# A change to a kernel

A Trainium2 kernel in raw Bass. Each change is traced through the code before it is run; then its result is given, and at the end why.

## The inputs

From the reference program:

~~~python
kernel_name = 'mk_perceiver_d1_seqx_r4_b5f8c8'
~~~

The reference program's inputs, by name, type and shape:

~~~text
x: float32 [64, 32, 256]
ctx_768: float32 [64, 257, 192]
L0_xattn_Wq: float32 [256, 256]
L0_xattn_bq: float32 [256]
L0_xattn_Wk: float32 [192, 256]
L0_xattn_bk: float32 [256]
L0_xattn_Wv: float32 [192, 256]
L0_xattn_bv: float32 [256]
L0_xattn_Wo: float32 [256, 256]
L0_xattn_bo: float32 [256]
L0_attn_W: float32 [256, 256]
L0_attn_proj: float32 [256]
L0_attn_concat_w: float32 [256, 512]
L0_attn_concat_b: float32 [256]
L0_ffn_Wg: float32 [8, 256]
L0_ffn_W1: float32 [8, 1024, 256]
L0_ffn_b1: float32 [8, 1024]
L0_ffn_Wo: float32 [256, 512]
L0_ffn_bo: float32 [256]
~~~

## The kernel

This version passes the check below. Parts that the changes do not touch are left out, as marked.

~~~python
from contextlib import ExitStack
import numpy as np
import concourse.bass as bass
from concourse import mybir
ALU = mybir.AluOpType
ACT = mybir.ActivationFunctionType
AX = mybir.AxisListType
F32 = mybir.dt.float32
F32R = mybir.dt.float32r
F16 = mybir.dt.float16
I32 = mybir.dt.int32
T, NQ, C, CK, NK = 64, 32, 256, 192, 257
# ... lines 13 to 15 left out
NTILE = NT // 128
# ... lines 17 to 19 left out
E, HF = 8, 512
# ... lines 21 to 33 left out
C_ONE = 498
# ... lines 35 to 37 left out
C_END = 659
# ... lines 39 to 67 left out
def build(nc, d, out, vx_d, w1_d, y_d, g_d):
    ctx = ExitStack()
    with ctx:
        def sem(name):
            return ctx.enter_context(nc.semaphore(name))
        S4 = ctx.enter_context(nc.psum_tensor("scores", [128, 4, 512], F32))
        B = [S4[:, i, :] for i in range(4)]
        B += [ctx.enter_context(nc.psum_tensor(f"bank{i}", [128, 512], F32)) for i in range(4, 8)]
        top = [0]
        def area(start, end):
            top[0] = [BASE + int(start * KB), BASE + int(end * KB)]
        def put(name, shape, dt=F32):
            size = 2 if dt == F16 else 4
            for n in shape[1:]:
                size *= n
            size = -(-size // 32) * 32
            at, end = top[0]
            assert at + size <= end, (name, at + size - end)
            top[0][0] += size
            return nc.alloc_sbuf_tensor_at(name, shape, dt, offset=at)
        area(0, 27)
        cst = put("cst", [128, C_END])
        xb = put("xb", [128, NTILE, C])
# ... lines 91 to 93 left out
        mv = put("mv", [128, NTILE, 2])
        rs = put("rs", [128, NTILE])
        epw = put("epw", [128, 2, NTILE])
        WgT = put("WgT", [128, 2, E])
        gl = put("gl", [128, NTILE, E])
        g8 = put("g8", [128, NTILE, E])
# ... lines 100 to 103 left out
        gs = put("gs", [128, 4, NTILE])
        cmb = put("cmb", [128, 2, NTILE])
# ... lines 106 to 154 left out
        s_cl = sem("s_cl")
# ... lines 156 to 204 left out
        uses = [(("t", 0, k), s_t0e, k + 1) for k in range(2)] + [(("q", 0, m), s_qe, m + 1) for m in range(2)]
# ... lines 206 to 224 left out
        with nc.Block() as block:
            @block.sync
            def _(sp):
# ... lines 228 to 232 left out
                sp.dma_start(cst[:, :], d["cst"]).then_inc(s_c, 16)
# ... lines 234 to 277 left out
                for j in range(3, NPAIR):
# ... lines 279 to 296 left out
                    if j == 22:
                        sp.wait_ge(s_t0, 8)
                        sp.dma_start(xb[0:64, :, :], xbd[0]).then_inc(s_xb, 16)
                        sp.dma_start(xb[64:128, :, :], xbd[1]).then_inc(s_xb, 16)
            @block.gpsimd
            def _(g):
                g.memset(epw[:, 0, :], EPS).then_inc(s_ep, 1)
                g.memset(epw[:, 1, :], -0.5).then_inc(s_ep, 1)
                g.memset(vx[:, :, :, 32:33], 1.0).then_inc(s_v1, 1)
                g.memset(Vs[:, :, :, :, 32:33], 1.0).then_inc(s_v1, 1)
                def rstd(c):
# ... lines 308 to 311 left out
                    g.tensor_tensor(rs[:, k], mv[:, k, 1], epw[:, 0, k], ALU.add).then_inc(s_ep, 1)
                    g.wait_ge(s_ep, 3 + c)
                    g.tensor_tensor(rs[:, k], rs[:, k], epw[:, 1, k], ALU.pow).then_inc(s_rs, 1)
                    g.wait_ge(s_rs, c + 1)
                def wlow(n, h):
# ... lines 317 to 319 left out
                    g.tensor_tensor(lo[:, c], wA[:, n % 2, c], hi[:, c].bitcast(F32), ALU.subtract).then_inc(s_wsd, 1)
                    g.wait_ge(s_wsd, 2 * n + h + 1)
                rstd(0)
                def split(j, n):
# ... lines 324 to 336 left out
                    else:
                        g.wait_ge(s_lo, 2 * j + 1)
                        g.tensor_tensor(hA[64:128, b, 1, :, :], cx[64:128, b, 1, :, :],
                                        hA[64:128, b, 1, :, :].bitcast(F32), ALU.subtract).then_inc(s_lo, 1)
# ... lines 341 to 372 left out
                for i in range(T + 2):
# ... lines 374 to 388 left out
                    if i % 2 and 0 <= q < 2 * E:
                        g.wait_ge(w_h, q + 1)
                        g.tensor_tensor(whl[q % 2][:, 1, :], wst[q % 2][:, :], whl[q % 2][:, 0, :].bitcast(F32),
                                        ALU.subtract).then_inc(w_l, 1)
# ... lines 393 to 400 left out
                    if 47 <= i < 47 + NTILE:
                        m = i - 47
                        g.tensor_tensor(xb[:, m, :], xb[:, m, :], base[:, :], ALU.add).then_inc(s_xbb, 1)
                        g.wait_ge(s_xbb, m + 1)
            @block.vector
            def _(v):
                def stats(c):
# ... lines 408 to 410 left out
                    for n in range(4 * c, 4 * c + 4):
                        v.wait_ge(s_st, n + 1)
                        v.bn_aggr(mv[:, n, :], st[:, n, :]).then_inc(s_mv, 1)
                def xnorm(c):
                    v.wait_ge(s_mv, 4 * c + 4)
                    v.wait_ge(s_rs, c + 1)
                    for n in range(4 * c, 4 * c + 4):
                        v.tensor_scalar(xa[:, n, :], xa[:, n, :], mv[:, n, 0:1], rs[:, n:n + 1],
                                        ALU.subtract, ALU.mult).then_inc(s_xn, 1)
                def qevac(c):
                    for m in range(2):
                        v.wait_ge(s_q, 2 * c + m + 1)
                        v.tensor_scalar(qT[:, m, 512 * c:512 * c + 512], held("q", c, m)[:, :], bcol[:, m:m + 1], 0.25,
                                        ALU.add, ALU.mult).then_inc(s_qe, 1)
# ... lines 425 to 430 left out
                v.tensor_tensor(wL[:, :, :], wA[:, :, :], wH[:, :, :].bitcast(F32), ALU.subtract).then_inc(s_wl, 1)
# ... lines 432 to 436 left out
                v.tensor_tensor(base[:, :], B[1][:, 0:C], bcc[:, 0, :], ALU.add).then_inc(s_basee, 1)
                def clip(i, p):
# ... lines 439 to 442 left out
                    v.tensor_scalar(Pm[:, i % 2, 2 * p:2 * p + 2, :], S4[:, 2 * p:2 * p + 2, 0:NK], -CLAMP, CLAMP,
                                    ALU.max, ALU.min).then_inc(s_cl, 1)
                def negmax(i, p):
                    v.wait_ge(s_cl, 2 * i + p + 1)
# ... lines 447 to 454 left out
                def total(i):
# ... lines 456 to 459 left out
                    v.tensor_tensor(Os[:, i % 2, :, :].rearrange("p a b -> p (a b)"), pO[:, 0:4 * VC],
                                    tm[:, i % 2, :, :].rearrange("p a b -> p (a b)"), ALU.add).then_inc(s_oa, 1)
                def recip(i):
                    v.wait_ge(s_oa, i + 1)
                    v.reciprocal(rc[:, i % 2, :], Os[:, i % 2, :, 32]).then_inc(s_rc, 1)
# ... lines 465 to 468 left out
                def bias_rows():
# ... lines 470 to 473 left out
                    v.tensor_tensor(bt[:, :], bcc[:, 1, :], bR[:, 0:C].bitcast(F32), ALU.subtract).then_inc(s_br, 1)
# ... lines 475 to 478 left out
                    v.scalar_tensor_tensor(out=bR[:, 0:C], in0=bt[:, :], scalar=ident[:, 1:2],
                                           in1=bR[:, C:2 * C].bitcast(F32), op0=ALU.mult, op1=ALU.add).then_inc(s_br, 1)
# ... lines 481 to 505 left out
            def _(a):
# ... lines 507 to 570 left out
            def _(t):
                t.wait_ge(s_c, 48)
                def take(*key):
                    n = spot[key]
                    if n >= 3:
                        _, s, val = uses[n - 3]
                        t.wait_ge(s, val)
                    return B[4 + n % 3]
# ... lines 579 to 612 left out
                def scores(i):
                    t.wait_ge(s_qb, i + 1)
                    t.wait_ge(s_ke, 2 * i + 2)
                    if i:
                        t.wait_ge(s_cl, 2 * i)
                    for g in range(4):
                        r = slice(32 * g, 32 * g + 32)
                        for m in range(2):
                            mm = t.matmul(B[g][64 * m:64 * m + 64, 0:NKP], QF[r, i % 2, m, :], kT[r, i % 2, m, :],
                                          start=True, stop=True, skip_group_check=True)
                        if g % 2:
                            mm.then_inc(s_s, 1)
                def transp(i, p):
                    b = take("p", i, p)
# ... lines 627 to 632 left out
                def weigh(i):
# ... lines 634 to 638 left out
                    first = True
                    for p in range(2):
                        t.wait_ge(s_pte[p], i + 1)
                        for gg in range(2):
                            g = 2 * p + gg
                            for c in range(2):
                                for h in range(2):
                                    r = slice(64 * h, 64 * h + 64)
                                    mm = t.matmul(pO[r, VC * g:VC * g + VC], PT[:, i % 2, p, 2 * gg + c, r],
                                                  Vs[:, i % 4, c, 4 * h + g, :], start=first, stop=(c == 1),
# ... lines 649 to 658 stand in the diff
                                      start=True, stop=True, skip_group_check=True)
                    return mm
                qturn(0)
                qproj(0)
                t.wait_ge(s_w, 16 * 6)
                t.wait_ge(s_w3, 16 * 5)
                for k in range(2):
                    K = 128 - 64 * k
                    mm = t.matmul(B[0][0:T, 0:C], c256[0:K, k, :], wA[0:K, k, C:2 * C], start=(k == 0), stop=(k == 1))
                mm.then_inc(s_vx, 1)
                for k in range(2):
                    mm = t.matmul(B[1][:, 0:C], bcol[:, 4 + k:5 + k].broadcast_to([128, 128]), Wo[:, k, :],
# ... lines 671 to 701 left out
        xn = put("xn", [128, 4, C])
# ... lines 703 to 708 left out
        yn = put("yn", [128, 4, C])
        gh = put("gh", [128, 2, 512])
        nb = put("nb", [128, 2, NTILE])
        u_y = sem("u_y")
        u_x = sem("u_x")
        u_st = sem("u_st")
        u_mv = sem("u_mv")
        u_r = sem("u_r")
        u_rs = sem("u_rs")
        u_xn = sem("u_xn")
# ... lines 719 to 734 left out
        u_o = sem("u_o")
        u_z = sem("u_z")
# ... lines 737 to 740 left out
        f_mv = sem("f_mv")
        f_r = sem("f_r")
        f_rs = sem("f_rs")
        f_yn = sem("f_yn")
        f_yd = sem("f_yd")
        f_t = sem("f_t")
        f_hi = sem("f_hi")
        f_g = sem("f_g")
# ... lines 749 to 761 stand in the diff
                uses += [(("h", c, m), u_he, 2 * c + m + 1) for m in range(2)]
            if k < 4:
# ... lines 764 to 782 stand in the diff
                sp.wait_ge(s_ote, T)
                def load_expert(e):
# ... lines 785 to 791 stand in the diff
                    sp.wait_ge(w_s[p], 128)
                for e in range(5):
                    load_expert(e)
                sp.wait_ge(u_y, 8)
                load_expert(5)
                for c in range(3):
                    store_y(c)
                sp.wait_ge(u_o, 8)
# ... lines 800 to 806 stand in the diff
                t.wait_ge(s_w2, 48)
                t.wait_ge(s_wsd, 6)
                t.wait_ge(s_br, 5)
                def take(*key):
                    n = place[key]
                    if n >= 8:
                        _, s, val = uses[n - 8]
                        t.wait_ge(s, val)
                    return B[n % 8]
                def attended(c):
                    for h in range(2):
                        b = take("y", c, h)
                        for jj in range(2):
                            j = 4 * c + 2 * h + jj
                            for m in range(2):
                                mm = t.matmul(b[:, C * jj:C * jj + C], OT[:, m, 128 * j:128 * j + 128], Wo[:, m, :],
                                              start=(m == 0), stop=(m == 1))
                        mm.then_inc(u_y, 1)
                def hidden(c):
                    t.wait_ge(u_tl, 2 * c + 2)
                    for m in range(2):
                        b = take("h", c, m)
                        e = 0
                        for h in range(2):
                            s = slice(128 * m, 128 * m + 128)
                            for w, x in ((0, xTh), (1, xTh), (0, xTl)):
                                mm = t.matmul(b[:, :], WaR[:, w, h, s], x[:, c % 2, h, :], start=(e == 0), stop=(e == 5))
                                e += 1
                        mm.then_inc(u_h, 1)
                def turned(c):
# ... lines 837 to 843 stand in the diff
                    b = take("s", c)
                    for h in range(2):
                        t.wait_ge(u_he, 2 * c + h + 1)
                        for r in range(2):
                            mm = t.matmul(b[64 * r:64 * r + 64, 0:256].rearrange("p (j s) -> p j s", s=64),
                                          bcol[:, 6 + h:7 + h].broadcast_to([128, 64]),
                                          hp[:, h, :].rearrange("p (j r s) -> p j r s", r=2, s=64)[:, :, r, :],
                                          start=(h == 0), stop=(h == 1), skip_group_check=True)
                    mm.then_inc(u_sc, 1)
                def products(c):
                    for h in range(2):
                        b = take("Y", c, h)
                        e = 0
                        for jj in range(2):
                            s = slice(256 * h + 128 * jj, 256 * h + 128 * jj + 128)
                            for i in range(2):
                                for x, w in ((xTh, 0), (xTh, 1), (xTl, 0)):
                                    mm = t.matmul(b[:, C * jj:C * jj + C], x[:, c % 2, i, s], WcR[:, w, i, C:2 * C],
                                                  start=(e == 0), stop=(e == 11), skip_group_check=True)
                                    e += 1
                        mm.then_inc(u_yp, 1)
                def direct(c):
                    for h in range(2):
                        b = take("ay", c, h)
                        t.matmul(b[:, :], oneR[:, :], bR[:, :], start=True, stop=False, skip_group_check=True)
                        for jj in range(2):
                            s = slice(256 * h + 128 * jj, 256 * h + 128 * jj + 128)
                            for i in range(2):
# ... lines 872 to 883 stand in the diff
                        b = bank("ay", c, h)
                        for jj in range(2):
                            j = 2 * h + jj
# ... lines 887 to 907 stand in the diff
                        hidden(c)
                    if k < 4:
# ... lines 910 to 923 stand in the diff
                def link(ins):
                    cnt[0] += 1
                    ins.then_inc(u_ch, 1)
                    v.wait_ge(u_ch, cnt[0])
                def bc(ap):
                    return ap.unsqueeze(2).broadcast_to([128, 4, E])
                def first(c):
                    for h in range(2):
                        v.wait_ge(u_y, 2 * c + h + 1)
                        j = 4 * c + 2 * h
                        v.tensor_tensor(xb[:, j:j + 2, :], bank("y", c, h)[:, :].rearrange("p (a c) -> p a c", a=2),
                                        xb[:, j:j + 2, :], ALU.add).then_inc(u_x, 1)
                    for j in range(4):
                        v.wait_ge(u_x, 2 * c + j // 2 + 1)
                        v.bn_stats(st[:, 4 * c + j, :], xb[:, 4 * c + j, :]).then_inc(u_st, 1)
                    for j in range(4 * c, 4 * c + 4):
                        v.wait_ge(u_st, j + 1)
                        v.bn_aggr(mv[:, j, :], st[:, j, :]).then_inc(u_mv, 1)
                def lowered(c):
                    if c >= 2:
                        v.wait_ge(u_o, 2 * (c - 1))
                    for h in range(2):
# ... lines 946 to 953 stand in the diff
                    v.wait_ge(u_sc, c + 1)
                    if c:
                        v.wait_ge(u_a, 2 * c)
                    v.tensor_tensor(L[:, :, :], bank("s", c)[:, 0:256].rearrange("p (j s) -> p j s", s=64),
                                    cst[:, C_MN:C_MN + 64].unsqueeze(1).broadcast_to([128, 4, 64]), ALU.add
                                    ).then_inc(u_l, 1)
                    v.wait_ge(u_l, c + 1)
                    v.tensor_reduce(sm[:, 0, :], L[:, :, :], AX.X, ALU.max, negate=True).then_inc(u_nm, 1)
                def weighted(c):
                    v.wait_ge(u_ex, 4 * c + 4)
                    link(v.reciprocal(sm[:, 2, :], sm[:, 1, :]))
# ... lines 965 to 967 left out
                    for h in range(2):
                        r = slice(64 * h, 64 * h + 64)
                        v.tensor_tensor(Ab[r, :, 64 * h:64 * h + 64], L[r, :, :],
                                        sm[r, 2, :].unsqueeze(2).broadcast_to([64, 4, 64]), ALU.mult).then_inc(u_a, 1)
                def third(c):
                    v.wait_ge(u_b2, c + 1)
                    for h in range(2):
                        v.wait_ge(u_z, 2 * c + h + 1)
                        j = 4 * c + 2 * h
                        v.scalar_tensor_tensor(out=xb[:, j:j + 2, :],
                                               in0=zs[:, h, :].rearrange("p (a c) -> p a c", a=2), scalar=m01,
                                               in1=xb[:, j:j + 2, :], op0=ALU.mult, op1=ALU.add).then_inc(u_x3, 1)
                    for j in range(4 * c, 4 * c + 4):
                        v.wait_ge(u_x3, j // 2 + 1)
                        v.bn_stats(st[:, j, :], xb[:, j, :]).then_inc(f_st, 1)
                    for j in range(4 * c, 4 * c + 4):
                        v.wait_ge(f_st, j + 1)
                        v.bn_aggr(mv[:, j, :], st[:, j, :]).then_inc(f_mv, 1)
                def gate(c):
                    k = slice(4 * c, 4 * c + 4)
                    v.wait_ge(f_g, c + 1)
# ... lines 989 to 1002 stand in the diff
                        v.wait_ge(f_gt, 8 * c + j - 4 * c + 1)
                        v.max_index(gi[:, j, :], g8[:, j, :], gl[:, j, :]).then_inc(f_gt, 1)
                    v.wait_ge(f_gt, 8 * c + 8)
                    link(v.tensor_copy(gs[:, 0:2, k], gi[:, k, 0:2].rearrange("p n a -> p a n")))
                    iot = cst[:, C_IOTA:C_IOTA + 8].unsqueeze(1).broadcast_to([128, 4, E])
                    v.tensor_tensor(oh[:, 0, k, :], iot, bc(gs[:, 0, k]), ALU.is_equal)
                    link(v.tensor_tensor(oh[:, 1, k, :], iot, bc(gs[:, 1, k]), ALU.is_equal))
                    link(v.tensor_tensor(Mk[:, k, :], oh[:, 0, k, :], oh[:, 1, k, :], ALU.add))
# ... lines 1011 to 1029 stand in the diff
                        lowered(k)
                    if 0 <= k - 1 < 4:
                        masked(k - 1)
                    if k < 4:
# ... lines 1034 to 1043 stand in the diff
                g.memset(Ab[:, :, :], 0.0).then_inc(u_az, 1)
                def scales(n, c, moments, step, done):
# ... lines 1046 to 1062 stand in the diff
                def normed(c):
                    a.wait_ge(u_rs, c + 1)
# ... lines 1065 to 1071 stand in the diff
                def final_norm(c):
                    a.wait_ge(f_rs, c + 1)
# ... lines 1074 to 1080 stand in the diff
                def squashed(c):
                    for m in range(2):
                        a.wait_ge(u_h, 2 * c + m + 1)
                        if c:
                            a.wait_ge(u_sc, c)
                        a.activation(hp[:, m, :], bank("h", c, m)[:, :], ACT.Tanh).then_inc(u_he, 1)
                def highs(c):
                    if c >= 2:
                        a.wait_ge(u_o, 2 * (c - 1))
                    for h in range(2):
                        a.wait_ge(u_t, 2 * c + h + 1)
                        a.activation(xTh[:, c % 2, h, :], bank("t", c, h)[:, :], ACT.Copy).then_inc(u_te, 1)
                def exps(c):
# ... lines 1094 to 1096 left out
                    for j in range(4):
                        a.activation(L[:, j, :], L[:, j, :], ACT.Exp, bias=sm[:, 0, j:j + 1],
                                     accum_out=sm[:, 1, j:j + 1]).then_inc(u_ex, 1)
                def values(c):
                    for h in range(2):
                        a.wait_ge(u_yp, 2 * c + h + 1)
                        if c:
                            a.wait_ge(u_o, 2 * c)
                        a.activation(Yv[:, 2 * h:2 * h + 2, :].rearrange("p a c -> p (a c)"), bank("Y", c, h)[:, :], ACT.Copy
                                     ).then_inc(u_ye, 1)
                def weights(c):
                    a.wait_ge(u_at, c + 1)
                    if c:
                        a.wait_ge(u_o, 2 * c)
                    a.activation(AT[:, :, :].rearrange("p j n -> p (j n)"), bank("at", c)[:, :], ACT.Copy
                                 ).then_inc(u_ate, 1)
                def outs(c):
                    for h in range(2):
                        a.wait_ge(u_o, 2 * c + h + 1)
                        if c:
# ... lines 1117 to 1138 stand in the diff
                        exps(k - 1)
# ... lines 1140 to 1150 stand in the diff
        xl = put("xl", [128, 2, 2, 128], F32R)
        WoT = put("WoT", [128, 4, C])
        area(167, 207.75)
        bb = put("bb", [128, E, 1024])
        keep4 = top[0][0]
        th = put("th", [128, E, 16])
        ps = put("ps", [128, NTILE, E])
        te = put("te", [128, 40, E])
        A16 = put("A16", [128, 4, 128], F16)
        B16 = put("B16", [128, 32, 40], F16)
        top[0][0] = keep4
        sg = put("sg", [128, 2, 512])
        gg = put("gg", [128, 2, 512])
        area(22.375, 23.875)
        rq = put("rq", [128, 2, 2, NTILE], I32)
        rf = put("rf", [128, 2, 2, NTILE])
        ew = put("ew", [1, 2, 40], I32)
        i16 = put("i16", [128, 128], F16)
        area(26.3125, 27)
        ti = put("ti", [128, E])
        tj = put("tj", [128, 3, E])
        pf = put("pf", [128, 2, NTILE])
        pi = put("pi", [128, 2, NTILE], I32)
        tf = put("tf", [128, 40])
        inv = put("inv", [128, 40], I32)
        area(27, 60)
# ... lines 1177 to 1214 left out
        with nc.Block() as block:
            @block.sync
            def _(sp):
# ... lines 1218 to 1231 left out
            def _(g):
# ... lines 1233 to 1239 left out
                g.wait_ge(f_yd, 64)
# ... lines 1241 to 1256 left out
            def glu(v, i):
                w = v.value_load(ew[0:1, 1, i:i + 1], min_val=0, max_val=(E - 1) * 1024)
                bf = bb[:, :, :].rearrange("p e n -> p (e n)")
                if i < E and i % 2 == 0:
# ... lines 1261 to 1264 left out
                v.tensor_tensor(sg[:, i % 2, :], ab(i)[1][:, :], bf[:, bass.DynSlice(w + 512, 512)], ALU.add
# ... lines 1266 to 1269 left out
                v.tensor_tensor(gg[:, i % 2, :], ab(i)[0][:, :], bf[:, bass.DynSlice(w, 512)], ALU.add
# ... lines 1271 to 1273 left out
                v.tensor_tensor(gg[:, i % 2, :], gg[:, i % 2, :], sg[:, i % 2, :], ALU.mult).then_inc(e_g, 1)
            def final(v, j):
# ... lines 1276 to 1278 left out
                v.tensor_tensor(fo[:, j % 4, :], B[4 + j % 4][:, 0:C], xb[:, j, :], ALU.add).then_inc(c_f, 1)
            @block.vector
            def _(v):
                cnt = [0]
                def link(ins):
                    cnt[0] += 1
                    ins.then_inc(r_c, 1)
# ... lines 1286 to 1291 stand in the diff
                                     cst[:, C_TH:C_TH + 16].unsqueeze(1).broadcast_to([128, E, 16]), ALU.is_gt))
                link(v.tensor_reduce(ti[:, :], th[:, :, :], AX.X, ALU.add))
                link(v.tensor_copy(tj[:, 0, :], ti[:, :]))
                a, b = 0, 1
                for s in (1, 2, 4):
                    v.tensor_copy(tj[:, b, 0:s], tj[:, a, 0:s]).then_inc(r_c, 1)
                    cnt[0] += 1
                    link(v.tensor_tensor(tj[:, b, s:E], tj[:, a, s:E], tj[:, a, 0:E - s], ALU.add))
                    a, b = b, a
                incl = tj[:, a, :]
                link(v.tensor_tensor(tj[:, 2, :], incl, ti[:, :], ALU.subtract))
                link(v.tensor_scalar(tj[:, 2, :], tj[:, 2, :], 128.0, None, ALU.mult))
                link(v.tensor_tensor(ps[:, :, :], B[0][:, 0:128].rearrange("p (n e) -> p n e", e=E),
                                     tj[:, 2, :].unsqueeze(1).broadcast_to([128, NTILE, E]), ALU.add))
                for k in range(2):
                    link(v.tensor_tensor(oh[:, k, :, :], oh[:, k, :, :], ps[:, :, :], ALU.mult))
                    link(v.tensor_reduce(pf[:, k, :], oh[:, k, :, :], AX.X, ALU.add))
                link(v.tensor_copy(pi[:, :, :], pf[:, :, :]))
                v.tensor_scalar(rq[:, 0, :, :], pi[:, :, :], 127, None, ALU.bitwise_and).then_inc(r_c, 1)
                cnt[0] += 1
                link(v.tensor_scalar(rq[:, 1, :, :], pi[:, :, :], 7, None, ALU.logical_shift_right))
                v.tensor_copy(rf[:, :, :, :], rq[:, :, :, :]).then_inc(r_f, 1)
                v.wait_ge(r_f, 1)
                for k in range(2):
                    v.tensor_tensor(choice_rows(k), i16[:, 0:40].unsqueeze(1).broadcast_to([128, NTILE, 40]),
                                    rf[:, 1, k, :].unsqueeze(2).broadcast_to([128, NTILE, 40]), ALU.is_equal
                                    ).then_inc(r_B0, 1)
                for n in range(32):
# ... lines 1320 to 1322 left out
                    v.tensor_scalar(A16[:, n % 4, :], i16[:, :], rf[:, 0, k, j:j + 1], None, ALU.is_equal
                                    ).then_inc(r_A, 1)
                link(v.tensor_tensor(te[:, :, :], cst[:, C_I128:C_I128 + 40].unsqueeze(2).broadcast_to([128, 40, E]),
                                     incl.unsqueeze(1).broadcast_to([128, 40, E]), ALU.is_ge))
                link(v.tensor_reduce(tf[:, :], te[:, :, :], AX.X, ALU.add))
                link(v.tensor_scalar(tf[:, :], tf[:, :], float(E - 1), None, ALU.min))
                v.tensor_scalar(ew[:, 0, :], tf[0:1, :], 4096.0, None, ALU.mult).then_inc(r_ew, 1)
# ... lines 1330 to 1335 stand in the diff
                    v.tensor_tensor(xl[:, i % 2, :, :].rearrange("p k n -> p (k n)"), tb(i)[:, 0:C],
                                    xh[:, i % 2, :, :].rearrange("p k n -> p (k n)").bitcast(F32), ALU.subtract
                                    ).then_inc(e_lo, 1)
                    if i:
                        glu(v, i - 1)
                    if i >= 2 and i - 2 < NTILE:
                        n = i - 2
                        v.scalar_tensor_tensor(out=xb[:, n, :], in0=bcc[:, 2, :], scalar=gs[:, 0, n:n + 1],
                                               in1=xb[:, n, :], op0=ALU.mult, op1=ALU.add).then_inc(r_b3, 1)
                glu(v, NS - 1)
                v.wait_ge(r_b3, NTILE)
                for j in range(NTILE):
# ... lines 1348 to 1350 left out
                    v.tensor_scalar(zc[:, j % 2, :], cg[:, j % 4, 0, :], cmb[:, 0, j:j + 1], None, ALU.mult
                                    ).then_inc(c_m, 1)
                    v.wait_ge(c_m, j + 1)
                    v.scalar_tensor_tensor(out=zc[:, j % 2, :], in0=cg[:, j % 4, 1, :], scalar=cmb[:, 1, j:j + 1],
                                           in1=zc[:, j % 2, :], op0=ALU.mult, op1=ALU.add).then_inc(c_z, 1)
# ... lines 1356 to 1360 left out
            def _(a):
                def high(i):
                    a.wait_ge(e_t, i + 1)
                    if i >= 2:
# ... lines 1365 to 1370 stand in the diff
                        high(i + 1)
                    a.wait_ge(e_ad, 2 * i + 1)
                    a.activation(sg[:, i % 2, :], sg[:, i % 2, :], ACT.Sigmoid).then_inc(e_sg, 1)
                for j in range(NTILE):
# ... lines 1375 to 1377 left out
                    a.activation(zT[:, j % 2, :], B[j % 2][:, :], ACT.Copy).then_inc(c_te, 1)
            @block.tensor
            def _(t):
                t.wait_ge(u_cum, NTILE)
                M = Mk[:, :, :].rearrange("p n e -> p (n e)")
                t.matmul(B[0][:, 0:128], cst[:, C_U:C_U + 128], M, start=True, stop=False, skip_group_check=True)
                t.matmul(B[0][:, 0:128], cst[:, C_ONE:C_ONE + 128], cum[:, 0:NTILE, :].rearrange("p n e -> p (n e)"),
# ... lines 1385 to 1398 stand in the diff
                        t.wait_ge(e_lo, i - 1)
                    for k in range(2):
                        mm = t.transpose(tb(i)[:, 128 * k:128 * k + 128], Xg[:, i % 3, 128 * k:128 * k + 128], ident)
                    mm.then_inc(e_t, 1)
                turn(0)
                for i in range(NS):
                    if i + 1 < NS:
                        turn(i + 1)
                    w = t.value_load(ew[0:1, 0, i:i + 1], min_val=0, max_val=(E - 1) * 4096)
# ... lines 1408 to 1419 left out
                def back(j):
# ... lines 1421 to 1423 left out
                    for m in range(4):
                        mm = t.transpose(B[j % 2][:, 128 * m:128 * m + 128], zc[:, j % 2, 128 * m:128 * m + 128], ident)
# ... lines 1426 to 1479 left out
~~~

## The check

Each version is built for the chip and then run in the instruction-level simulator with its race detector on. The run must end, and the outputs must be finite and agree with the reference within bounds. A version can fail by a data race, a semaphore race, a deadlock, NaN or inf, wrong values, a read of memory that it has not written, or a refusal by the build. The simulator fills memory that was never written with NaN and refuses most reads of bytes that still belong to an earlier tile.

## Change 1, to the kernel above

~~~diff
--- before.py
+++ after.py
@@ -649,10 +649,18 @@
                                                   skip_group_check=True)
                                 first = False
                     return mm
+                def busy(n):
+                    for _ in range(n):
+                        t.matmul(B[0][:, :], cst[:, C_ONE:C_ONE + 128], cst[:, 0:512], start=True, stop=True,
+                                 skip_group_check=True)
                 def gather(i):
+                    if i == T - 1:
+                        t.wait_ge(s_cl, 2 * T)
+                        busy(1)
                     t.wait_ge(s_m, i + 1)
                     if i == T - 1:
                         t.wait_ge(s_ote, i)
+                        busy(1)
                     for hh in range(2):
                         mm = t.matmul(pO[64 * hh:64 * hh + 64, 256:320],
                                       Mb[:, i % 2, hh, :, :].rearrange("p g c -> p (g c)"), R2[:, hh, :],
@@ -749,13 +757,16 @@
         f_gl = sem("f_gl")
         f_gs = sem("f_gs")
         f_ge = sem("f_ge")
+        f_yv = sem("f_yv")
+        f_hv = sem("f_hv")
+        u_xv = sem("u_xv")
         f_gt = sem("f_gt")
         w_r = sem("w_r")
         w_b = [sem(f"w_b{e}") for e in range(4)]
         w_o = sem("w_o")
         m01 = cst[:, C_M01:C_M01 + 1]
         m10 = cst[:, C_M01 + 1:C_M01 + 2]
-        uses = [(("y", 0, h), u_x, h + 1) for h in range(2)]
+        uses = [(("y", c, h), u_x, 2 * c + h + 1) for c in range(2) for h in range(2)]
         for k in range(6):
             c = k - 1
             if 0 <= c < 4:
@@ -764,19 +775,24 @@
                 uses += [(("t", k, h), u_tl, 2 * k + h + 1) for h in range(2)]
             if 0 <= c < 4:
                 uses += [(("s", c), u_l, c + 1)]
-            if k + 1 < 4:
-                uses += [(("y", k + 1, h), u_x, 2 * (k + 1) + h + 1) for h in range(2)]
+            if k + 2 < 4:
+                uses += [(("y", k + 2, h), u_x, 2 * (k + 2) + h + 1) for h in range(2)]
             if 0 <= c < 4:
                 uses += [(("Y", c, h), u_ye, 2 * c + h + 1) for h in range(2)]
                 uses += [(("ay", c, h), u_z, 2 * c + h + 1) for h in range(2)]
+            if k == 5:
+                uses += [(("idle",), u_o, 8)]
+            if 0 <= k - 2 < 4:
+                uses += [(("t3", k - 2, h), f_hi, 2 * (k - 2) + h + 1) for h in range(2)]
+            if 0 <= c < 4:
                 uses += [(("at", c), u_ate, c + 1)]
-            c = k - 2
-            if 0 <= c < 4:
-                uses += [(("t3", c, h), f_hi, 2 * c + h + 1) for h in range(2)]
-                uses += [(("g", c), f_gl, c + 1)]
+            if 0 <= k - 2 < 4:
+                uses += [(("g", k - 2), f_gl, k - 1)]
         place = {u[0]: n for n, u in enumerate(uses)}
         def bank(*key):
             return B[place[key] % 8]
+        def on_scalar(c):
+            return 4 * c + 2
         with nc.Block() as block:
             @block.sync
             def _(sp):
@@ -785,7 +801,9 @@
                     sp.dma_start(W1[:, 4096 * e:4096 * e + 4096].bitcast(F32), w1_d[e].rearrange("p a k n -> p (a k n)")
                                  ).then_inc(w_r, 16)
                 def store_y(c):
-                    sp.wait_ge(f_yn, 4 * c + 4)
+                    sp.wait_ge(f_yn, min(4 * c + 4, 14))
+                    if c == 3:
+                        sp.wait_ge(f_yv, 2)
                     sp.dma_start(y_d.rearrange("(n p) c -> p n c", p=128)[:, 4 * c:4 * c + 4, :], yn[:, :, :]
                                  ).then_inc(f_yd, 16)
                 for p in range(2):
@@ -800,7 +818,6 @@
                 load_expert(6)
                 load_expert(7)
                 store_y(3)
-                sp.wait_ge(f_yd, 64)
             @block.tensor
             def _(t):
                 t.wait_ge(s_ote, T)
@@ -837,7 +854,10 @@
                     for h in range(2):
                         b = take("t", c, h)
                         for j in range(4):
-                            t.wait_ge(u_xn, 4 * c + j + 1)
+                            if c == 0 and j < 2:
+                                t.wait_ge(u_xv, j + 1)
+                            else:
+                                t.wait_ge(u_xn, 4 * c + j - 1)
                             mm = t.transpose(b[:, 128 * j:128 * j + 128], xn[:, j, 128 * h:128 * h + 128], ident)
                         mm.then_inc(u_t, 1)
                 def logits(c):
@@ -872,12 +892,13 @@
                                 for x, w in ((xTh, 0), (xTh, 1), (xTl, 0)):
                                     t.matmul(b[:, C * jj:C * jj + C], x[:, c % 2, i, s], WcR[:, w, i, 0:C],
                                              start=False, stop=False, skip_group_check=True)
-                def mixed(c):
+                def crossed(c):
                     b = take("at", c)
                     t.wait_ge(u_a, 2 * c + 2)
                     for j in range(4):
                         mm = t.transpose(b[:, 128 * j:128 * j + 128], Ab[:, j, :], ident)
                     mm.then_inc(u_at, 1)
+                def mixed(c):
                     t.wait_ge(u_ate, c + 1)
                     t.wait_ge(u_ye, 2 * c + 2)
                     for h in range(2):
@@ -887,21 +908,35 @@
                             mm = t.matmul(b[:, C * jj:C * jj + C], AT[:, j, :], Yv[:, j, :],
                                           start=False, stop=(jj == 1), skip_group_check=True)
                         mm.then_inc(u_o, 1)
-                def gated(c):
+                def lifted(c):
                     for h in range(2):
                         b = take("t3", c, h)
                         for j in range(4):
-                            t.wait_ge(f_yn, 4 * c + j + 1)
+                            if c == 3 and j < 2:
+                                t.wait_ge(f_yv, j + 1)
+                            else:
+                                t.wait_ge(f_yn, 4 * c + j + 1 - 2 * (c == 3))
                             mm = t.transpose(b[:, 128 * j:128 * j + 128], yn[:, j, 128 * h:128 * h + 128], ident)
                         mm.then_inc(f_t, 1)
+                def gated(c):
                     b = take("g", c)
-                    t.wait_ge(f_hi, 2 * c + 2)
+                    if c < 3:
+                        t.wait_ge(f_hi, 2 * c + 2)
+                    else:
+                        t.wait_ge(f_hi, 7)
+                        t.wait_ge(f_hv, 1)
                     for j in range(4):
                         for h in range(2):
                             mm = t.matmul(b[:, E * j:E * j + E], gh[:, h, 128 * j:128 * j + 128], WgT[:, h, :],
                                           start=(h == 0), stop=(h == 1))
                     mm.then_inc(f_g, 1)
+                def busy(n):
+                    b = take("idle")
+                    for _ in range(n):
+                        t.matmul(b[:, :], cst[:, C_ONE:C_ONE + 128], cst[:, 0:512], start=True, stop=True,
+                                 skip_group_check=True)
                 attended(0)
+                attended(1)
                 for k in range(6):
                     c = k - 1
                     if 0 <= c < 4:
@@ -910,14 +945,24 @@
                         turned(k)
                     if 0 <= c < 4:
                         logits(c)
-                    if k + 1 < 4:
-                        attended(k + 1)
+                    if k + 2 < 4:
+                        attended(k + 2)
                     if 0 <= c < 4:
                         products(c)
                         direct(c)
-                        mixed(c)
+                    if k == 5:
+                        t.wait_ge(u_z, 8)
+                        busy(2)
+                        t.wait_ge(f_mv, 16)
+                        busy(2)
+                    if 0 <= k - 2 < 4:
+                        lifted(k - 2)
+                    if 0 <= c < 4:
+                        crossed(c)
                     if 0 <= k - 2 < 4:
                         gated(k - 2)
+                    if 0 <= c < 4:
+                        mixed(c)
             @block.vector
             def _(v):
                 cnt = [0]
@@ -946,8 +991,26 @@
                         v.wait_ge(u_te, 2 * c + h + 1)
                         v.tensor_tensor(xTl[:, c % 2, h, :], bank("t", c, h)[:, :], xTh[:, c % 2, h, :].bitcast(F32),
                                         ALU.subtract).then_inc(u_tl, 1)
+                def normed():
+                    v.wait_ge(u_r, 2)
+                    for j in range(2):
+                        v.tensor_scalar(xn[:, j, :], xb[:, j, :], mv[:, j, 0:1], rs[:, j:j + 1],
+                                        ALU.subtract, ALU.mult).then_inc(u_xv, 1)
+                def final_norm():
+                    v.wait_ge(f_t, 6)
+                    v.wait_ge(f_yd, 48)
+                    v.wait_ge(f_r, 8)
+                    for j in range(2):
+                        v.tensor_scalar(yn[:, j, :], xb[:, 12 + j, :], mv[:, 12 + j, 0:1], rs[:, 12 + j:13 + j],
+                                        ALU.subtract, ALU.mult).then_inc(f_yv, 1)
+                def gate_in():
+                    v.wait_ge(f_t, 8)
+                    v.wait_ge(f_g, 3)
+                    v.tensor_copy(gh[:, 1, :], bank("t3", 3, 1)[:, :]).then_inc(f_hv, 1)
                 def kept(c):
-                    v.wait_ge(u_xn, 4 * c + 4)
+                    if c == 0:
+                        v.wait_ge(u_xv, 2)
+                    v.wait_ge(u_xn, on_scalar(c))
                     v.scalar_tensor_tensor(out=xb[:, 4 * c:4 * c + 4, :], in0=xn[:, :, :], scalar=m10,
                                            in1=xb[:, 4 * c:4 * c + 4, :], op0=ALU.mult, op1=ALU.add).then_inc(u_b2, 1)
                 def masked(c):
@@ -989,14 +1052,6 @@
                     v.tensor_copy(gl[:, k, :], bank("g", c)[:, 0:4 * E].rearrange("p (n e) -> p n e", e=E)
                                   ).then_inc(f_gl, 1)
                     v.wait_ge(f_gl, c + 1)
-                    link(v.tensor_reduce(gs[:, 0, k], gl[:, k, :], AX.X, ALU.max))
-                    v.tensor_tensor(gl[:, k, :], gl[:, k, :], bc(gs[:, 0, k]), ALU.subtract).then_inc(f_gs, 1)
-                def choose(c):
-                    k = slice(4 * c, 4 * c + 4)
-                    v.wait_ge(f_ge, c + 1)
-                    link(v.tensor_reduce(gs[:, 1, k], gl[:, k, :], AX.X, ALU.add))
-                    link(v.reciprocal(gs[:, 2, k], gs[:, 1, k]))
-                    link(v.tensor_tensor(gl[:, k, :], gl[:, k, :], bc(gs[:, 2, k]), ALU.mult))
                     for j in range(4 * c, 4 * c + 4):
                         v.max(g8[:, j, :], gl[:, j, :]).then_inc(f_gt, 1)
                     for j in range(4 * c, 4 * c + 4):
@@ -1011,19 +1066,14 @@
                     for j in range(4 * c, 4 * c + 4):
                         v.tensor_tensor(cum[:, j + 1, :], cum[:, j, :], Mk[:, j, :], ALU.add).then_inc(u_cum, 1)
                         v.wait_ge(u_cum, j + 1)
-                    link(v.tensor_tensor(gs[:, 2, k], g8[:, k, 0], g8[:, k, 1], ALU.add))
-                    link(v.tensor_scalar(gs[:, 2, k], gs[:, 2, k], 1e-9, None, ALU.add))
-                    link(v.reciprocal(gs[:, 3, k], gs[:, 2, k]))
-                    link(v.tensor_tensor(cmb[:, :, k], g8[:, k, 0:2].rearrange("p n a -> p a n"),
-                                         gs[:, 3, k].unsqueeze(1).broadcast_to([128, 2, 4]), ALU.mult))
                 v.wait_ge(s_ote, T)
                 v.wait_ge(s_w2, 48)
                 v.wait_ge(s_xbb, NTILE)
                 link(v.memset(cum[:, 0, :], 0.0))
                 first(0)
-                for k in range(7):
-                    if 0 <= k - 3 < 4:
-                        gate(k - 3)
+                normed()
+                first(1)
+                for k in range(6):
                     if 0 <= k - 2 < 4:
                         third(k - 2)
                     if k < 4:
@@ -1034,10 +1084,13 @@
                         kept(k)
                     if 0 <= k - 1 < 4:
                         weighted(k - 1)
-                    if k + 1 < 4:
-                        first(k + 1)
-                    if 0 <= k - 3 < 4:
-                        choose(k - 3)
+                    if k + 2 < 4:
+                        first(k + 2)
+                    if k == 5:
+                        final_norm()
+                        gate_in()
+                    if 0 <= k - 2 < 4:
+                        gate(k - 2)
             @block.gpsimd
             def _(g):
                 g.wait_ge(s_ote, T)
@@ -1046,17 +1099,18 @@
                     k = slice(4 * c, 4 * c + 4)
                     g.wait_ge(moments, 4 * c + 4)
                     g.tensor_tensor(rs[:, k], mv[:, k, 1], epw[:, 0, k], ALU.add).then_inc(step, 1)
-                    g.tensor_scalar(nb[:, n, k], mv[:, k, 0], -1.0, 1.0, ALU.mult, ALU.mult).then_inc(step, 1)
-                    g.wait_ge(step, 3 * c + 2)
+                    g.wait_ge(step, 2 * c + 1)
                     g.tensor_tensor(rs[:, k], rs[:, k], epw[:, 1, k], ALU.pow).then_inc(step, 1)
-                    g.wait_ge(step, 3 * c + 3)
-                    g.tensor_tensor(nb[:, n, k], nb[:, n, k], rs[:, k], ALU.mult).then_inc(done, 1)
+                    g.wait_ge(step, 2 * c + 2)
+                    g.scalar_tensor_tensor(out=nb[:, n, k], in0=mv[:, k, 0], scalar=-1.0, in1=rs[:, k],
+                                           op0=ALU.mult, op1=ALU.mult).then_inc(done, 1)
                 scales(0, 0, u_mv, u_r, u_rs)
+                scales(0, 1, u_mv, u_r, u_rs)
                 for k in range(6):
                     if 0 <= k - 2 < 4:
                         scales(1, k - 2, f_mv, f_r, f_rs)
-                    if k + 1 < 4:
-                        scales(0, k + 1, u_mv, u_r, u_rs)
+                    if k + 2 < 4:
+                        scales(0, k + 2, u_mv, u_r, u_rs)
             @block.scalar
             def _(a):
                 a.wait_ge(s_ote, T)
@@ -1065,7 +1119,7 @@
                     if c:
                         a.wait_ge(u_t, 2 * c)
                         a.wait_ge(u_b2, c)
-                    for j in range(4):
+                    for j in range(2 * (c == 0), 4):
                         n = 4 * c + j
                         a.activation(xn[:, j, :], xb[:, n, :], ACT.Identity, bias=nb[:, 0, n:n + 1],
                                      scale=rs[:, n:n + 1]).then_inc(u_xn, 1)
@@ -1074,7 +1128,7 @@
                     if c:
                         a.wait_ge(f_t, 2 * c)
                         a.wait_ge(f_yd, 16 * c)
-                    for j in range(4):
+                    for j in range(2 * (c == 3), 4):
                         n = 4 * c + j
                         a.activation(yn[:, j, :], xb[:, n, :], ACT.Identity, bias=nb[:, 1, n:n + 1],
                                      scale=rs[:, n:n + 1]).then_inc(f_yn, 1)
@@ -1117,22 +1171,17 @@
                             a.wait_ge(u_x3, 2 * (c - 1) + h + 1)
                         a.activation(zs[:, h, :], bank("ay", c, h)[:, :], ACT.Tanh).then_inc(u_z, 1)
                 def gate_in(c):
-                    for h in range(2):
+                    for h in range(2 - (c == 3)):
                         a.wait_ge(f_t, 2 * c + h + 1)
                         if c:
                             a.wait_ge(f_g, c)
                         a.activation(gh[:, h, :], bank("t3", c, h)[:, :], ACT.Copy).then_inc(f_hi, 1)
-                def gate_exp(c):
-                    a.wait_ge(f_gs, c + 1)
-                    a.activation(gl[:, 4 * c:4 * c + 4, :], gl[:, 4 * c:4 * c + 4, :], ACT.Exp).then_inc(f_ge, 1)
                 normed(0)
-                for k in range(7):
+                for k in range(6):
                     if 0 <= k - 1 < 4:
                         squashed(k - 1)
                     if k < 4:
                         highs(k)
-                    if 0 <= k - 3 < 4:
-                        gate_exp(k - 3)
                     if 0 <= k - 2 < 4:
                         final_norm(k - 2)
                     if 0 <= k - 1 < 4:
@@ -1140,11 +1189,11 @@
                         values(k - 1)
                     if k + 1 < 4:
                         normed(k + 1)
+                    if 0 <= k - 2 < 4:
+                        gate_in(k - 2)
                     if 0 <= k - 1 < 4:
                         weights(k - 1)
                         outs(k - 1)
-                    if 0 <= k - 2 < 4:
-                        gate_in(k - 2)
         area(155, 167)
         Xg = put("Xg", [128, 3, C])
         xh = put("xh", [128, 2, 2, 128], F32R)
@@ -1286,6 +1335,9 @@
                     v.wait_ge(r_c, cnt[0])
                 v.wait_ge(u_ch, 1)
                 v.tensor_copy(i16[:, :], cst[:, C_I128:C_I128 + 128]).then_inc(r_b, 1)
+                v.tensor_tensor(gs[:, 1, :], g8[:, :, 1], g8[:, :, 0], ALU.subtract).then_inc(f_gs, 1)
+                v.tensor_tensor(gl[:, :, :], gl[:, :, :], g8[:, :, 0].unsqueeze(2).broadcast_to([128, NTILE, E]),
+                                ALU.subtract).then_inc(f_gs, 1)
                 v.wait_ge(r_p, 1)
                 link(v.tensor_copy(ti[:, :], B[0][:, 128:136]))
                 link(v.tensor_tensor(th[:, :, :], ti[:, :].unsqueeze(2).broadcast_to([128, E, 16]),
@@ -1330,6 +1382,15 @@
                 v.tensor_scalar(ew[:, 1, :], tf[0:1, :], 1024.0, None, ALU.mult).then_inc(r_ew, 1)
                 v.wait_ge(r_i, 32)
                 v.tensor_copy(inv[:, :], B[1][:, 0:40]).then_inc(r_iv, 1)
+                v.wait_ge(f_ge, 2)
+                link(v.tensor_reduce(gs[:, 2, :], gl[:, :, :], AX.X, ALU.add))
+                link(v.reciprocal(gs[:, 0, :], gs[:, 2, :]))
+                link(v.tensor_tensor(gs[:, 1, :], gs[:, 1, :], gs[:, 0, :], ALU.mult))
+                link(v.tensor_tensor(gs[:, 2, :], gs[:, 0, :], gs[:, 1, :], ALU.add))
+                link(v.tensor_scalar(gs[:, 2, :], gs[:, 2, :], 1e-9, None, ALU.add))
+                link(v.reciprocal(gs[:, 3, :], gs[:, 2, :]))
+                link(v.tensor_tensor(cmb[:, :, :], gs[:, 0:2, :],
+                                     gs[:, 3, :].unsqueeze(1).broadcast_to([128, 2, NTILE]), ALU.mult))
                 link(v.tensor_tensor(gs[:, 0, :], cmb[:, 0, :], cmb[:, 1, :], ALU.add))
                 for i in range(NS):
                     v.wait_ge(e_hi, i + 1)
@@ -1365,6 +1426,9 @@
                         a.wait_ge(e_h, 2 * (i - 1))
                     a.activation(xh[:, i % 2, :, :].rearrange("p k n -> p (k n)"), tb(i)[:, 0:C], ACT.Copy
                                  ).then_inc(e_hi, 1)
+                a.wait_ge(f_gs, 2)
+                a.activation(gs[:, 1, :], gs[:, 1, :], ACT.Exp).then_inc(f_ge, 1)
+                a.activation(gl[:, :, :], gl[:, :, :], ACT.Exp).then_inc(f_ge, 1)
                 high(0)
                 for i in range(NS):
                     if i + 1 < NS:
@@ -1385,14 +1449,23 @@
                          start=False, stop=True, skip_group_check=True)
                 t.matmul(B[0][:, 128:136], cst[:, C_ONE:C_ONE + 128], cum[:, NTILE, :], start=True, stop=True,
                          skip_group_check=True).then_inc(r_p, 1)
+                def busy(n, width=512):
+                    for _ in range(n):
+                        t.matmul(B[7][:, 0:width], cst[:, C_ONE:C_ONE + 128], cst[:, 0:width], start=True, stop=True,
+                                 skip_group_check=True)
+                busy(5)
                 for n in range(32):
                     t.wait_ge(r_A, n + 1)
                     t.wait_ge(r_B1, n // NTILE + 1)
                     t.matmul(B[1][:, 0:40], A16[:, n % 4, :], B16[:, n, :], start=(n == 0), stop=(n == 31)
                              ).then_inc(r_i, 1)
+                    if n % 4 == 3:
+                        busy(1, 256)
                 t.wait_ge(r_ew, 2)
+                busy(1)
                 t.wait_ge(w_r, 128)
                 t.wait_ge(r_iv, 1)
+                busy(4)
                 def turn(i):
                     t.wait_ge(e_x[i % 3], 16 * (i // 3 + 1))
                     if i >= 2:
~~~

### Trace

1. Hunks in order.
- `gather` gains `busy` matmuls on B[0] at i = T-1.
- New semaphores are `f_yv`, `f_hv` and `u_xv`.
- `uses` is reordered, with `idle` added and `attended` two steps ahead.
- `store_y` thresholds change, and SP's last `f_yd` wait goes.
- `turned`, `lifted` and `gated` thresholds change; `mixed` is split into `crossed` and `mixed`.
- Vector gains `normed`, `final_norm` and `gate_in`. The gate's softmax leaves block 2, and the selection of `choose` moves into `gate`.
- Pool `scales` has two steps.
- Scalar loops shrink, and `gate_in` moves up.
- In block 3, Vector reads `g8` and `gl`, Scalar exponentiates `gs` and `gl`, and Vector finishes `cmb`.
- Tensor gains `busy` on B[7].

2. Does the attention `busy` overwrite live scores? `t.wait_ge(s_cl, 2 * T)` = 128 covers both clips of all 64 steps. Operands end at columns 626 and 512, below C_END 659. The output is one 2 KiB bank. B[0]'s readers are finished.

3. Bank numbering.
- y0 0,1; y1 2,3; t0 4,5; y2 6,7.
- k=1: h 8,9; t 10,11; s 12; y3 13,14; Y 15,16; ay 17,18; at 19.
- k=2: h 20,21; t 22,23; s 24; Y 25,26; ay 27,28; t3 29,30; at 31; g 32.
- k=3: 33 to 45. k=4: 46 to 56. k=5: idle 57, t3 58,59, g 60.

The Tensor order `lifted`, `crossed`, `gated`, `mixed` agrees. The two `take("idle")` calls reuse one key.

4. Is there a cycle? Take 18 waits for use 10, `u_tl` 3. That comes from `lowered(1)`, which needs `turned(1)`, issued earlier. Take 30 waits for `u_tl` 5 from `lowered(2)`, behind `third(0)`, whose `u_z` 2 follows `mixed(0)`. Take 40 waits for g0, `f_gl` 1, which `gate(0)` gives at k=2. Take 53 waits for `f_gl` 2, given at k=3. Take 57 waits for `u_ye` 7. Use 59 names `f_hi` 8, which is never reached because the total is 7, but take 67 does not exist. Scalar's `gate_in(0)` precedes `weights(1)`, and Tensor's `lifted(0)` does not need `weights(1)`. No cycle appears here.

5. Counts. `u_xn` receives 2, then 4 each: 2, 6, 10, 14, equal to `on_scalar`. `turned` waits `4c+j-1`: c=0 j=2 gives 1, c=1 j=0 gives 3, c=3 j=3 gives 14. `f_yn` ends at 14; `lifted(3)` waits 13 and 14, with `f_yv` 1 and 2 for the others. `store_y(3)` waits 14 and `f_yv` 2. These balance.

6. Vector `normed` waits `u_r` 2, after pow(0), which itself followed `u_mv` 4, so `mv` and `rs` are complete. `final_norm` waits `f_r` 8, `f_t` 6 and `f_yd` 48, covering moments, transposes and the earlier store. `gate_in` waits `f_t` 8 and `f_g` 3 before writing `gh[:, 1]`; Tensor waits `f_hv` 1. Each access has its wait.

7. Pool: `step` is 2c+1 after the add and 2c+2 after pow, and the combined operation reads `rs` after that. All operands are SBUF. The Trainium skill does not say whether Pool has this two-operator form.

8. SP's removed `f_yd` wait: Pool still has `g.wait_ge(f_yd, 64)` in block 3. Whether another buffer overlays `yn` sooner depends on left-out lines.

9. Block 3 now reads `g8` and `gl`. Previously the printed uses of both ended in block 2. Which bytes does `area(22.375, 23.875)` cover? That is 22912 to 24448 from BASE, 1536 bytes, inside the first area(0, 27).
- `cst` 659·4 = 2636, rounded to 2656. `xb` 16·256·4 = 16384, ending at 19040.
- `mv` 128, `rs` 64, `epw` 128 and `WgT` 64 make 384, giving 19424 plus three left-out lines.
- `gl` starts at 22912 if those lines hold 3488 bytes. Names used without a printed allocation fit exactly: `bcc` with rows 0 to 2 is 3072, `st` (16 tiles of 6 statistics) 384, `bcol` with columns up to 7 is 32. The sum is 3488.

10. Test from the other side. The overlay likely lies on bytes that were dead in block 3 before the change. `gl` 512, `g8` 512 and the index tile `gi` 512 make exactly 1536, and end at 24448 = 23.875 KB. Next come `oh` 1024, `Mk` 512, `cum` 17·8·4 = 544, `gs` 256 and `cmb` 128: 26912. The following overlay starts at 26.3125 KB = 26944, 32 bytes on. Block 3 used `oh`, `Mk`, `cum`, `gs` and `cmb` even before the change, so they are likely not the reused bytes. The left-out allocations are inferred, but both boundaries agree.

11. Placement in the overlay: `rq` 2·2·16·4 = 256 at 0..256, `rf` 256..512, `ew` 320 at 512..832, `i16` 256 at 832..1088. So `rq` and `rf` lie on `gl`, `ew` on `g8` bytes 0..320, and `i16` on `g8` bytes 320..512, tiles 10 to 15, plus 64 bytes of `gi`.

12. Block 3's Vector order is `v.tensor_copy(i16[:, :], ...).then_inc(r_b, 1)`, then `v.tensor_tensor(gs[:, 1, :], g8[:, :, 1], g8[:, :, 0], ...)`, with no wait between. The read overlaps a write just issued. The Trainium skill's Vector page says the drain does not make a same-engine read-after-write safe. Even with order, the logits of tiles 10 to 15 are gone.

13. Across engines: Scalar runs `a.activation(gl[:, :, :], gl[:, :, :], ACT.Exp)` after `f_gs` 2. Vector later writes `rq` and `rf` over the same 512 bytes. Its printed wait `v.wait_ge(f_ge, 2)` stands after `ew` and `inv`, far behind those writes. The waits on `r_c`, `r_p` and `r_f` have no printed tie to the Exp. So Scalar's read and write and Vector's writes are unordered. The removed `choose` and `gate_exp` had finished with `gl` in block 2.

14. The remaining `busy` matmuls write B[7] before Tensor's expert work, while the inverse map accumulates in B[1]. The bank differs, and Tensor matmuls complete in program order. No fault appears there.

15. Ranking: the `i16` write against the `g8` read comes first and is present on every schedule; the `gl` conflict between Scalar and Vector follows. Wrong gate weights would also result, but the race detector should meet the unordered accesses earlier. The forecast is a data race, with the left-out allocation order as the main uncertainty.

Verdict before the run: it fails with a data race (chance of passing: 8 in 100).

### Result

The version was refused by the build.

~~~text
ValueError: I-9938: Engine Pool is invalid for TensorScalarPtr instruction. Must be DVE. A scalar_tensor_tensor runs only on the Vector engine (DVE), and the compiler refuses the program. Use nc.vector.scalar_tensor_tensor
  line 1550, in kernel: build(nc, d, out, vx_d, w1_d, y_d, g_d)
  line 1094, in build: @block.gpsimd
  line 1107, in _: scales(0, 0, u_mv, u_r, u_rs)
  line 1105, in scales: g.scalar_tensor_tensor(out=nb[:, n, k], in0=mv[:, k, 0], scalar=-1.0, in1=rs[:, k],
~~~

## Trying a fix

The message says that `scalar_tensor_tensor` is refused on Pool and must run on DVE. Its line 1105 is that call in `scales`, line 1107 is `scales(0, 0, u_mv, u_r, u_rs)`, and line 1094 opens the Pool block. The change merged `-mean` and the product with `rs` into this form; step 7 left its legality open. A repair can give Pool `nb = -mean * rs` in permitted instructions. The former `tensor_scalar` and `tensor_tensor` pair does so and keeps the work on Pool. It restores three increments of `step` per chunk with pow the third, so pow ends at `3 * c + 3`. The two Vector waits on pow must follow: `u_r` 2 becomes 3, and `f_r` 8 becomes 12. No other printed Pool line uses the refused form.

~~~diff
--- before.py
+++ after.py
@@ -993,5 +993,5 @@
                                         ALU.subtract).then_inc(u_tl, 1)
                 def normed():
-                    v.wait_ge(u_r, 2)
+                    v.wait_ge(u_r, 3)
                     for j in range(2):
                         v.tensor_scalar(xn[:, j, :], xb[:, j, :], mv[:, j, 0:1], rs[:, j:j + 1],
@@ -1000,5 +1000,5 @@
                     v.wait_ge(f_t, 6)
                     v.wait_ge(f_yd, 48)
-                    v.wait_ge(f_r, 8)
+                    v.wait_ge(f_r, 12)
                     for j in range(2):
                         v.tensor_scalar(yn[:, j, :], xb[:, 12 + j, :], mv[:, 12 + j, 0:1], rs[:, 12 + j:13 + j],
@@ -1100,9 +1100,9 @@
                     g.wait_ge(moments, 4 * c + 4)
                     g.tensor_tensor(rs[:, k], mv[:, k, 1], epw[:, 0, k], ALU.add).then_inc(step, 1)
-                    g.wait_ge(step, 2 * c + 1)
+                    g.tensor_scalar(nb[:, n, k], mv[:, k, 0], -1.0, 1.0, ALU.mult, ALU.mult).then_inc(step, 1)
+                    g.wait_ge(step, 3 * c + 2)
                     g.tensor_tensor(rs[:, k], rs[:, k], epw[:, 1, k], ALU.pow).then_inc(step, 1)
-                    g.wait_ge(step, 2 * c + 2)
-                    g.scalar_tensor_tensor(out=nb[:, n, k], in0=mv[:, k, 0], scalar=-1.0, in1=rs[:, k],
-                                           op0=ALU.mult, op1=ALU.mult).then_inc(done, 1)
+                    g.wait_ge(step, 3 * c + 3)
+                    g.tensor_tensor(nb[:, n, k], nb[:, n, k], rs[:, k], ALU.mult).then_inc(done, 1)
                 scales(0, 0, u_mv, u_r, u_rs)
                 scales(0, 1, u_mv, u_r, u_rs)
~~~

The refused form is gone, and the pair that replaces it built in the passing version. The counts balance: pow of chunk 0 gives `u_r` 3 and pow of chunk 3 gives `f_r` 12. The refusal likely hid the overlay of steps 11 to 13: `i16` is written over `g8`, and `rq` and `rf` over `gl`, while block 3 now reads both. That rests on left-out allocations whose sizes fit exactly, so a race is the likelier outcome. Chance of passing: 10 in 100.

The patched version read memory that it had not written, or went out of bounds.

~~~text
RuntimeError: Attempt to read data for sbuf tensor g8_59 (id: 16) accessed memory that's potentially conflicting with
  - i16_10208 (line 87, 
~~~

### A second try, on top of the first

The first try cured the build refusal; a fault that it hid now shows, the one in steps 11 and 12. The message, cut after `line 87, `, names a read of `g8` that conflicts with `i16`. The overlay at 22.375 puts `rq` and `rf` at bytes 0 to 512, likely all of `gl`, `ew` at 512 and `i16` at 832 to 1088, likely on `g8`. The change moved reads of both into block 3, after the write of `i16`. A repair must finish each read before its bytes are reused. The two subtractions go first, and `i16` waits for `f_gs` 2, which also protects `g8` from `ew`. The sum of `gl` moves before `rq`, after `f_ge` 2, and raises `f_gs` to 3, awaited before `rq`. This needs no new space, whereas moving buffers would rest on left-out allocations.

~~~diff
--- before.py
+++ after.py
@@ -1335,8 +1335,9 @@
                     v.wait_ge(r_c, cnt[0])
                 v.wait_ge(u_ch, 1)
-                v.tensor_copy(i16[:, :], cst[:, C_I128:C_I128 + 128]).then_inc(r_b, 1)
                 v.tensor_tensor(gs[:, 1, :], g8[:, :, 1], g8[:, :, 0], ALU.subtract).then_inc(f_gs, 1)
                 v.tensor_tensor(gl[:, :, :], gl[:, :, :], g8[:, :, 0].unsqueeze(2).broadcast_to([128, NTILE, E]),
                                 ALU.subtract).then_inc(f_gs, 1)
+                v.wait_ge(f_gs, 2)
+                v.tensor_copy(i16[:, :], cst[:, C_I128:C_I128 + 128]).then_inc(r_b, 1)
                 v.wait_ge(r_p, 1)
                 link(v.tensor_copy(ti[:, :], B[0][:, 128:136]))
@@ -1360,4 +1361,7 @@
                     link(v.tensor_reduce(pf[:, k, :], oh[:, k, :, :], AX.X, ALU.add))
                 link(v.tensor_copy(pi[:, :, :], pf[:, :, :]))
+                v.wait_ge(f_ge, 2)
+                v.tensor_reduce(gs[:, 2, :], gl[:, :, :], AX.X, ALU.add).then_inc(f_gs, 1)
+                v.wait_ge(f_gs, 3)
                 v.tensor_scalar(rq[:, 0, :, :], pi[:, :, :], 127, None, ALU.bitwise_and).then_inc(r_c, 1)
                 cnt[0] += 1
@@ -1383,6 +1387,4 @@
                 v.wait_ge(r_i, 32)
                 v.tensor_copy(inv[:, :], B[1][:, 0:40]).then_inc(r_iv, 1)
-                v.wait_ge(f_ge, 2)
-                link(v.tensor_reduce(gs[:, 2, :], gl[:, :, :], AX.X, ALU.add))
                 link(v.reciprocal(gs[:, 0, :], gs[:, 2, :]))
                 link(v.tensor_tensor(gs[:, 1, :], gs[:, 1, :], gs[:, 0, :], ALU.mult))
~~~

All reads of `g8` now end before `i16` and `ew`, and Scalar's Exp and Vector's sum of `gl` end before `rq` and `rf`. Scalar's wait for `f_gs` 2 precedes the third increment through `f_ge` 2, so the counts neither race nor form a cycle. Row 2 of `gs` has no other printed use in between. What remains is a left-out buffer over these bytes, or over `yn` while its last store is in flight after the removed SP wait. Chance of passing: 68 in 100.

The patched version passed the check.

The run confirms both repairs together; the patched version was not run on a chip. The patch cures both faults. It gives up Pool's two-step `scales` and an overlap: `i16` waits for the subtractions, and `rq` for Scalar's two Exps. No run tested the `gl` hunks alone. The second cause guesses at left-out allocations. It puts `i16`, "832 to 1088", likely on `g8`; by the same layout `g8` ends at 1024, and 64 bytes fall on `gi`.

## Why change 1 failed

Which engine may issue `scalar_tensor_tensor` is the build's rule, and it comes from the message. Before the change Pool formed `nb` with `g.tensor_scalar` and `g.tensor_tensor`, both of which it accepts, so `scales` built. No semaphore, byte or value is involved in the refusal, and no run began.

The second fault rests on the check's rule that most reads are refused once their bytes belong to another tile. A buffer may be laid over another only when, for the bytes they share, the last read and the last write of the old one are complete before the first write of the new one. Before the change the printed reads and writes of `gl` and `g8` ended in block 2, so the overlay in block 3 was safe.

On a chip. The build refuses this version, so no program exists and nothing reaches a chip.

The trace in hindsight. Step 7 reached the deciding instruction and left its legality open. It checked that the operands are in SBUF but not that the engine accepts the instruction, and step 15 dropped the open question. In the printed kernel every other `scalar_tensor_tensor` is issued on `v`, while Pool's old `scales` spelled the same product with `tensor_scalar` and `tensor_tensor`. Replacing a longer form by one new to that engine should have been weighed.

Step 15's forecast of a data race is false: it ranks the race only against wrong values, and a build refusal precedes any access.

The second fault was real. The first try's run bore out the overlap of `i16` and `g8` in steps 11 and 12, but as a refused read, not as a race. Step 12's appeal to a same-engine read-after-write does not decide it: the read wants the older contents of `g8`, so a wait between the two lines as they stood would not have helped. The conflict over `gl` in step 13 follows from the same layout, but no run reported it. The patched version keeps the overlay and finishes the reads first.

To carry over. When a change fuses several Pool instructions into one, check that the engine accepts the new instruction before its waits and bytes: `scalar_tensor_tensor` is refused on Pool and runs only on the Vector engine. A legality question left open must be carried into the ranking, ahead of any run-time fault. When a change moves reads into a later block, check which overlay has taken their bytes by then.
